# Pairwise-dot stage rebuilt around four-row matmuls with SBUF staging, and the Scalar engine's schedule adjusted to it

A Trainium2 kernel in raw Bass, reviewed for correctness before it was run.

## The reference

~~~python
import numpy as np
import jax
import jax.numpy as jnp
def _softmax(x, axis=-1):
    return jax.nn.softmax(x, axis=axis)
def _gelu(x):
    return jax.nn.gelu(x, approximate=True)
def _silu(x):
    return jax.nn.silu(x)
def _sigmoid(x):
    return jax.nn.sigmoid(x)
def _layernorm(x, axis=-1, eps=1e-05):
    m = jnp.mean(x, axis=axis, keepdims=True)
    v = jnp.var(x, axis=axis, keepdims=True)
    return (x - m) / jnp.sqrt(v + eps)
def _scatter_add(tgt, idx, src, axis=0):
    return tgt.at[idx].add(src)
def _segment_sum(src, seg, n):
    return jax.ops.segment_sum(src, seg, n)
kernel_name = 'mk_dlrm_tower_d1_rec_r8_786a94'
def setup_inputs(seed: int=0):
    np.random.seed(seed)
    _w = jnp.asarray
    def _rec_inputs():
        import jax
        import jax.numpy as jnp
        _tk = jax.random.key(seed)
        dense_ctx = jax.random.normal(jax.random.fold_in(_tk, 190), (2048, 16), jnp.float32)
        ids = jnp.stack([jax.random.randint(jax.random.fold_in(_tk, 200 + f), (2048,), 0, v, jnp.int32) for f, v in enumerate([12500, 12500, 125000, 12500, 1000, 1250, 1250, 12500, 1250, 12500, 1250, 1250, 12500, 1000, 1250, 12500, 1250, 12500, 1000, 1000, 1250, 1000, 1000, 1000, 1250, 1250, 1250])], axis=1)
        tbl_0 = 0.05 * jax.random.normal(jax.random.fold_in(_tk, 500 + 0), (12500, 128), jnp.float32)
        tbl_1 = 0.05 * jax.random.normal(jax.random.fold_in(_tk, 500 + 1), (12500, 128), jnp.float32)
        tbl_2 = 0.05 * jax.random.normal(jax.random.fold_in(_tk, 500 + 2), (125000, 128), jnp.float32)
        tbl_3 = 0.05 * jax.random.normal(jax.random.fold_in(_tk, 500 + 3), (12500, 128), jnp.float32)
        tbl_4 = 0.05 * jax.random.normal(jax.random.fold_in(_tk, 500 + 4), (1000, 128), jnp.float32)
        tbl_5 = 0.05 * jax.random.normal(jax.random.fold_in(_tk, 500 + 5), (1250, 128), jnp.float32)
        tbl_6 = 0.05 * jax.random.normal(jax.random.fold_in(_tk, 500 + 6), (1250, 128), jnp.float32)
        tbl_7 = 0.05 * jax.random.normal(jax.random.fold_in(_tk, 500 + 7), (12500, 128), jnp.float32)
        tbl_8 = 0.05 * jax.random.normal(jax.random.fold_in(_tk, 500 + 8), (1250, 128), jnp.float32)
        tbl_9 = 0.05 * jax.random.normal(jax.random.fold_in(_tk, 500 + 9), (12500, 128), jnp.float32)
        tbl_10 = 0.05 * jax.random.normal(jax.random.fold_in(_tk, 500 + 10), (1250, 128), jnp.float32)
        tbl_11 = 0.05 * jax.random.normal(jax.random.fold_in(_tk, 500 + 11), (1250, 128), jnp.float32)
        tbl_12 = 0.05 * jax.random.normal(jax.random.fold_in(_tk, 500 + 12), (12500, 128), jnp.float32)
        tbl_13 = 0.05 * jax.random.normal(jax.random.fold_in(_tk, 500 + 13), (1000, 128), jnp.float32)
        tbl_14 = 0.05 * jax.random.normal(jax.random.fold_in(_tk, 500 + 14), (1250, 128), jnp.float32)
        tbl_15 = 0.05 * jax.random.normal(jax.random.fold_in(_tk, 500 + 15), (12500, 128), jnp.float32)
        tbl_16 = 0.05 * jax.random.normal(jax.random.fold_in(_tk, 500 + 16), (1250, 128), jnp.float32)
        tbl_17 = 0.05 * jax.random.normal(jax.random.fold_in(_tk, 500 + 17), (12500, 128), jnp.float32)
        tbl_18 = 0.05 * jax.random.normal(jax.random.fold_in(_tk, 500 + 18), (1000, 128), jnp.float32)
        tbl_19 = 0.05 * jax.random.normal(jax.random.fold_in(_tk, 500 + 19), (1000, 128), jnp.float32)
        tbl_20 = 0.05 * jax.random.normal(jax.random.fold_in(_tk, 500 + 20), (1250, 128), jnp.float32)
        tbl_21 = 0.05 * jax.random.normal(jax.random.fold_in(_tk, 500 + 21), (1000, 128), jnp.float32)
        tbl_22 = 0.05 * jax.random.normal(jax.random.fold_in(_tk, 500 + 22), (1000, 128), jnp.float32)
        tbl_23 = 0.05 * jax.random.normal(jax.random.fold_in(_tk, 500 + 23), (1000, 128), jnp.float32)
        tbl_24 = 0.05 * jax.random.normal(jax.random.fold_in(_tk, 500 + 24), (1250, 128), jnp.float32)
        tbl_25 = 0.05 * jax.random.normal(jax.random.fold_in(_tk, 500 + 25), (1250, 128), jnp.float32)
        tbl_26 = 0.05 * jax.random.normal(jax.random.fold_in(_tk, 500 + 26), (1250, 128), jnp.float32)
        _rk = jax.random.fold_in(_tk, 7)
        W_top1 = 0.0521996 * jax.random.normal(jax.random.fold_in(_tk, 801), (367, 512), jnp.float32)
        W_top2 = 0.0441942 * jax.random.normal(jax.random.fold_in(_tk, 802), (512, 256), jnp.float32)
        W_top3 = 0.0625 * jax.random.normal(jax.random.fold_in(_tk, 803), (256, 1), jnp.float32)
        b_top1 = jnp.zeros((512,), jnp.float32)
        b_top2 = jnp.zeros((256,), jnp.float32)
        return (dense_ctx, ids, tbl_0, tbl_1, tbl_2, tbl_3, tbl_4, tbl_5, tbl_6, tbl_7, tbl_8, tbl_9, tbl_10, tbl_11, tbl_12, tbl_13, tbl_14, tbl_15, tbl_16, tbl_17, tbl_18, tbl_19, tbl_20, tbl_21, tbl_22, tbl_23, tbl_24, tbl_25, tbl_26, W_top1, b_top1, W_top2, b_top2, W_top3)
    dense_ctx, ids, tbl_0, tbl_1, tbl_2, tbl_3, tbl_4, tbl_5, tbl_6, tbl_7, tbl_8, tbl_9, tbl_10, tbl_11, tbl_12, tbl_13, tbl_14, tbl_15, tbl_16, tbl_17, tbl_18, tbl_19, tbl_20, tbl_21, tbl_22, tbl_23, tbl_24, tbl_25, tbl_26, W_top1, b_top1, W_top2, b_top2, W_top3 = _rec_inputs()
    def _L0_rec_setup():
        import jax, jax.numpy as jnp
        import numpy as np
        def _tri_indices(num_feas):
            return np.array([i * num_feas + j for j in range(1, num_feas) for i in range(j)], dtype=np.int32)
        key = jax.random.key(seed)
        batch, num_feas, embed_dim = (2048, 27, 128)
        inputs = jax.random.normal(key, (batch, num_feas, embed_dim), dtype=jnp.float32)
        return {'inputs': inputs, 'num_feas': num_feas}
    _L0_rec_all = _L0_rec_setup()
    _L0_rec_in = {k: v for k, v in _L0_rec_all.items() if k in ()}
    del _L0_rec_all
    return {'dense_ctx': dense_ctx, 'ids': ids, 'tbl_0': tbl_0, 'tbl_1': tbl_1, 'tbl_2': tbl_2, 'tbl_3': tbl_3, 'tbl_4': tbl_4, 'tbl_5': tbl_5, 'tbl_6': tbl_6, 'tbl_7': tbl_7, 'tbl_8': tbl_8, 'tbl_9': tbl_9, 'tbl_10': tbl_10, 'tbl_11': tbl_11, 'tbl_12': tbl_12, 'tbl_13': tbl_13, 'tbl_14': tbl_14, 'tbl_15': tbl_15, 'tbl_16': tbl_16, 'tbl_17': tbl_17, 'tbl_18': tbl_18, 'tbl_19': tbl_19, 'tbl_20': tbl_20, 'tbl_21': tbl_21, 'tbl_22': tbl_22, 'tbl_23': tbl_23, 'tbl_24': tbl_24, 'tbl_25': tbl_25, 'tbl_26': tbl_26, 'W_top1': W_top1, 'b_top1': b_top1, 'W_top2': W_top2, 'b_top2': b_top2, 'W_top3': W_top3}
def reference(dense_ctx, ids, tbl_0, tbl_1, tbl_2, tbl_3, tbl_4, tbl_5, tbl_6, tbl_7, tbl_8, tbl_9, tbl_10, tbl_11, tbl_12, tbl_13, tbl_14, tbl_15, tbl_16, tbl_17, tbl_18, tbl_19, tbl_20, tbl_21, tbl_22, tbl_23, tbl_24, tbl_25, tbl_26, W_top1, b_top1, W_top2, b_top2, W_top3):
    import jax
    import jax.numpy as jnp
    def _L0_rec_ref(inputs, num_feas):
        import jax, jax.numpy as jnp
        import numpy as np
        def _tri_indices(num_feas):
            return np.array([i * num_feas + j for j in range(1, num_feas) for i in range(j)], dtype=np.int32)
        dot = jnp.einsum('bnd,bmd->bnm', inputs, inputs)
        idx = jnp.asarray(_tri_indices(num_feas))
        flat = dot.reshape(inputs.shape[0], num_feas * num_feas)
        return flat[:, idx]
    e = jnp.stack([tbl_0[ids[:, 0]], tbl_1[ids[:, 1]], tbl_2[ids[:, 2]], tbl_3[ids[:, 3]], tbl_4[ids[:, 4]], tbl_5[ids[:, 5]], tbl_6[ids[:, 6]], tbl_7[ids[:, 7]], tbl_8[ids[:, 8]], tbl_9[ids[:, 9]], tbl_10[ids[:, 10]], tbl_11[ids[:, 11]], tbl_12[ids[:, 12]], tbl_13[ids[:, 13]], tbl_14[ids[:, 14]], tbl_15[ids[:, 15]], tbl_16[ids[:, 16]], tbl_17[ids[:, 17]], tbl_18[ids[:, 18]], tbl_19[ids[:, 19]], tbl_20[ids[:, 20]], tbl_21[ids[:, 21]], tbl_22[ids[:, 22]], tbl_23[ids[:, 23]], tbl_24[ids[:, 24]], tbl_25[ids[:, 25]], tbl_26[ids[:, 26]]], axis=1)
    z = _L0_rec_ref(e, 27)
    z = z.reshape(z.shape[0], -1)
    h = jnp.concatenate([z, dense_ctx], axis=1)
    h = jnp.maximum(h @ W_top1 + b_top1, 0.0)
    h = jnp.maximum(h @ W_top2 + b_top2, 0.0)
    y = h @ W_top3
    return y
_drawn_inputs = setup_inputs
def setup_inputs(seed=0):
    import zlib
    import numpy as np
    out = dict(_drawn_inputs(seed))
    spreads = {'b_top1': (0.0, 0.1), 'b_top2': (0.0, 0.1)}
    factors = {}
    for name, (base, spread) in spreads.items():
        noise = np.random.default_rng([zlib.crc32(name.encode()), seed]).standard_normal(out[name].shape)
        drawn = base * np.exp(spread * noise) if base else spread * noise
        out[name] = jnp.asarray(drawn.astype(out[name].dtype))
    for name, factor in factors.items():
        out[name] = (out[name] * factor).astype(out[name].dtype)
    return out
~~~

## The kernel before

This version passed the check below.

~~~python
from contextlib import ExitStack
import concourse.bass as bass
from concourse import mybir
P = 128
F32 = mybir.dt.float32
F32R = mybir.dt.float32r
I32 = mybir.dt.int32
ALU = mybir.AluOpType
ACT = mybir.ActivationFunctionType
ONE_HOT = (4, 13, 18, 19, 21, 22, 23)
ROWS = 125
def feature_order(feats):
    return [f for f in range(feats) if f not in ONE_HOT] + list(ONE_HOT)
def chunking(feats):
    half = (feats - 1) // 2
    per_chunk = -(-feats // 3)
    return half, per_chunk
def w1_rows(feats, dense):
    half, per_chunk = chunking(feats)
    order = feature_order(feats)
    pairs = feats * (feats - 1) // 2
    rows = []
    for i in range(feats):
        rows.append(pairs + i if i < dense else -2 if i == dense else -1)
        for k in range(1, half + 1):
            a, b = sorted((order[i], order[(i + k) % feats]))
            rows.append(b * (b - 1) // 2 + a)
    return rows
def dlrm_tower(nc, dense, idx_rows, ids_hot, tables, w1, w2, b2, w3, y):
    T, FEATS = idx_rows.shape[1:]
    D = tables[0].shape[1]
    DENSE = dense.shape[2]
    KR, KC, H1 = w1.shape
    C2 = w3.shape[1]
    H2 = C2 * P
    C1 = H1 // P
    TILE = P
    HALF, PER_CHUNK = chunking(FEATS)
    assert D == P and FEATS == 2 * HALF + 1 and KC * PER_CHUNK == FEATS and KR == PER_CHUNK * (HALF + 1)
    GATHERED = [f for f in range(FEATS) if f not in ONE_HOT]
    GF = len(GATHERED)
    O = len(ONE_HOT)
    QUAD = 4
    QUADS = -(-GF // QUAD)
    EB = 3
    HT = 2
    HALVES = T // HT
    HN = HT * TILE
    TB = 2 * HT
    PITCH = 28
    CH = [tables[f].shape[0] // ROWS for f in ONE_HOT]
    AT = [sum(CH[:o]) for o in range(O + 1)]
    GROUP = 2
    GROUPS = [c // GROUP for c in CH]
    GAT = [sum(GROUPS[:o]) for o in range(O + 1)]
    GH = GAT[O]
    SLOTS = 8
    BANKS = 3
    J = 4
    GROUPS32 = TILE // J
    PER_BANK = GROUPS32 // 2
    WRAP = HALF
    FROWS = FEATS + WRAP
    YB = 4
    assert all(tables[f].shape[0] == ROWS * c and c % GROUP == 0 for f, c in zip(ONE_HOT, CH))
    assert len(set(CH)) == 1
    SPLIT = 112
    def quad(q):
        return range(q * QUAD, min(GF, (q + 1) * QUAD))
    def plan(t):
        h, odd = divmod(t, HT)
        hots = []
        if h + 1 < HALVES:
            hots = [("hot", h + 1, o) for o in range(O * odd // HT, O * (odd + 1) // HT)]
        rest = [(kind, t - 1) for kind in ("flat", "layer1", "layer2", "layer3")] if t > 0 else []
        out = []
        for q in range(QUADS):
            out.append(("quad", t, q))
            out += hots[len(hots) * q // QUADS:len(hots) * (q + 1) // QUADS]
            out += rest[q:q + 1]
        return out
    PLANS = [plan(t) for t in range(T)]
    HOT0 = [("hot", 0, o) for o in range(O)]
    USE = {step: u for u, step in enumerate(
        HOT0 + [step for p in PLANS for step in p if step[0] in ("quad", "hot")])}
    TURNED = {step: i + 1 for i, step in enumerate(s for s in USE if s[0] == "quad")}
    def hots_of(t):
        return [step for step in PLANS[t] if step[0] == "hot"] if t < T else []
    ctx = ExitStack()
    with ctx:
        def sb(name, shape, dt=F32):
            return ctx.enter_context(nc.sbuf_tensor(name, shape, dt))
        def ps(name, shape):
            return ctx.enter_context(nc.psum_tensor(name, shape, F32))
        def sem(name):
            return ctx.enter_context(nc.semaphore(name))
        idx = sb("idx", [P, T, FEATS], I32)
        dense_sb = sb("dense_sb", [P, T, FEATS])
        emb = sb("emb", [P, EB, GF, D])
        tbl = sb("tbl", [P, 2, AT[O], D], F32R)
        ids = sb("ids", [P, 2, O, HN], I32)
        one_hot = sb("one_hot", [P, SLOTS, GROUP, HN], F32R)
        row_i = sb("row_i", [P, 1], I32)
        minus_row = sb("minus_row", [P, 1])
        embT = sb("embT", [P, TB, TILE, PITCH])
        flat = sb("flat", [P, FROWS, 32])
        pairs = sb("pairs", [P, 2, FEATS, HALF + 1])
        flatT = sb("flatT", [P, 2, KC, TILE])
        h1T = sb("h1T", [P, C1, TILE])
        h2T = sb("h2T", [P, C2, TILE])
        y_sb = sb("y_sb", [1, 2, YB * TILE])
        w1_sb = sb("w1_sb", [P, KC, H1])
        w2_sb = sb("w2_sb", [P, C1, H2])
        w3_sb = sb("w3_sb", [P, C2])
        b2_sb = sb("b2_sb", [P, C2])
        ident = sb("ident", [P, P])
        embT_feats = embT[:, :, :, :].rearrange("p t c f -> p t f c")
        raw_space = embT[:, HT:TB, :, :].rearrange("p t c f -> p (t c f)")
        raw_at = [AT[o] * D for o in range(O + 1)]
        assert raw_at[O] <= HT * TILE * PITCH
        embT_ps = [ps(f"embT_ps{i}", [P, 512]) for i in range(BANKS)]
        gram_ps = ps("gram_ps", [P, 2, 512])
        flat_ps = ps("flat_ps", [P, 512])
        h1_ps = ps("h1_ps", [P, 512])
        out_ps = ps("out_ps", [P, 512])
        def by_column(c0, c1):
            view = gram_ps[:, :, 0:PER_BANK * FEATS].rearrange("p b (g c) -> p c b g", c=FEATS)
            return view[:, c0:c1, :, :]
        def ring():
            whole = flat[:, :, :]
            return bass.AP(whole.tensor, whole.offset + 32, [list(whole.ap[0]), [33, FEATS], [32, HALF]])
        ident_zeroed = sem("ident_zeroed")
        ident_ready = sem("ident_ready")
        rows_numbered = sem("rows_numbered")
        minus_row_ready = sem("minus_row_ready")
        gram_zeroed = sem("gram_zeroed")
        ones_set = sem("ones_set")
        idx_first = sem("idx_first")
        idx_rest = sem("idx_rest")
        staged = [sem(f"staged{o}") for o in range(O)]
        high_ready = sem("high_ready")
        low_ready = sem("low_ready")
        ids_loaded = [sem(f"ids_loaded{b}") for b in range(2)]
        ids_relative = sem("ids_relative")
        hot_built = sem("hot_built")
        hot_used = sem("hot_used")
        weights_loaded = sem("weights_loaded")
        dense_loaded = sem("dense_loaded")
        gathered = [[sem(f"gathered{b}_{q}") for q in range(QUADS)] for b in range(EB)]
        turned = sem("turned")
        embT_ready = sem("embT_ready")
        dotted = sem("dotted")
        flat_filled = sem("flat_filled")
        dense_placed = sem("dense_placed")
        pairs_ready = sem("pairs_ready")
        flat_turned = sem("flat_turned")
        flatT_ready = sem("flatT_ready")
        h1_summed = sem("h1_summed")
        h1_ready = sem("h1_ready")
        h2_summed = sem("h2_summed")
        h2_ready = sem("h2_ready")
        y_summed = sem("y_summed")
        y_ready = sem("y_ready")
        y_stored = [sem(f"y_stored{b}") for b in range(2)]
        WEIGHTS = 16 * 4
        block = ctx.enter_context(nc.Block())
        def store(sp, b):
            sp.wait_ge(y_ready, YB * (b + 1))
            sp.dma_start(y[b * YB * TILE:(b + 1) * YB * TILE, :].rearrange("n a -> a n"),
                         y_sb[0:1, b % 2, :]).then_inc(y_stored[b % 2], 16)
        @block.sync
        def _(sp):
            def load_ids(h):
                if h >= 2:
                    sp.wait_ge(hot_built, GH * (h - 1))
                src = ids_hot[:, h * HN:(h + 1) * HN].unsqueeze(0).to_broadcast([P, O, HN])
                sp.dma_start(ids[:, h % 2, :, :], src).then_inc(ids_loaded[h % 2], 16)
            def load_table(o):
                rows = tables[ONE_HOT[o]].rearrange("(p c) d -> p (c d)", p=ROWS)
                for a, b in ((0, SPLIT), (SPLIT, ROWS)):
                    sp.dma_start(raw_space[a:b, raw_at[o]:raw_at[o + 1]], rows[a:b, :]).then_inc(staged[o], 16)
            sp.dma_start(idx[:, 0, :], idx_rows[:, 0, :]).then_inc(idx_first, 16)
            load_table(0)
            load_ids(0)
            for o in range(1, O):
                load_table(o)
            sp.dma_start(idx[:, 1:T, :], idx_rows[:, 1:T, :]).then_inc(idx_rest, 16)
            sp.dma_start(w1_sb[0:KR, :, :], w1).then_inc(weights_loaded, 16)
            sp.dma_start(w2_sb[:, :, :], w2.rearrange("(k p) n -> p k n", p=P)).then_inc(weights_loaded, 16)
            sp.dma_start(w3_sb[:, :], w3).then_inc(weights_loaded, 16)
            sp.dma_start(b2_sb[:, :], b2).then_inc(weights_loaded, 16)
            sp.wait_ge(ones_set, 1)
            sp.dma_start(dense_sb[:, :, 0:DENSE], dense).then_inc(dense_loaded, 16)
            load_ids(1)
            stored = 0
            for h in range(2, HALVES):
                load_ids(h)
                if h * HT >= (stored + 1) * YB + 2 * HT:
                    store(sp, stored)
                    stored += 1
            for b in range(stored, T // YB):
                store(sp, b)
            for b in range(2):
                sp.wait_ge(y_stored[b], 16 * (T // YB // 2))
        @block.gpsimd
        def _(pool):
            pool.memset(ident[:, :], 0.0).then_inc(ident_zeroed, 1)
            pool.wait_ge(ident_zeroed, 1)
            pool.affine_select(out=ident[:, :], in_=ident[:, :], compare_op=ALU.not_equal, fill=1.0, base=0,
                               pattern=[[-1, P]], channel_multiplier=1).then_inc(ident_ready, 1)
            pool.iota(row_i[:, :], pattern=[[0, 1]], base=0, channel_multiplier=-CH[0]).then_inc(rows_numbered, 1)
            for t in range(T):
                if t == 0:
                    pool.wait_ge(idx_first, 16)
                elif t == 1:
                    pool.wait_ge(idx_rest, 16)
                for q in range(QUADS):
                    if t >= EB:
                        pool.wait_ge(turned, TURNED["quad", t - EB, q])
                    for s in quad(q):
                        f = GATHERED[s]
                        pool.indirect_dma_start(
                            emb[:, t % EB, s, :], None, tables[f][:, :],
                            bass.IndirectOffsetOnAxis(ap=idx[:, t, f:f + 1], axis=0),
                        ).then_inc(gathered[t % EB][q], 16)
        @block.tensor
        def _(pe):
            def bank_of(step):
                u = USE[step]
                if u >= BANKS:
                    pe.wait_ge(embT_ready, u - BANKS + 1)
                return embT_ps[u % BANKS]
            def read_table(h, o):
                out = bank_of(("hot", h, o))
                if h == 0:
                    pe.wait_ge(low_ready, o + 1)
                for i in range(GROUPS[o]):
                    k = h * GH + GAT[o] + i
                    pe.wait_ge(hot_built, k + 1)
                    for c in range(GROUP):
                        chunk = i * GROUP + c
                        for part in range(2):
                            mm = pe.matmul(out[:, 0:HN], tbl[0:ROWS, part, AT[o] + chunk, :],
                                           one_hot[0:ROWS, k % SLOTS, c, :],
                                           start=(chunk == 0 and part == 0),
                                           stop=(chunk == CH[o] - 1 and part == 1))
                    mm.then_inc(hot_used, 1)
            def turn(t, q):
                pe.wait_ge(gathered[t % EB][q], 16 * len(quad(q)) * (t // EB + 1))
                out = bank_of(("quad", t, q))
                for i, s in enumerate(quad(q)):
                    mm = pe.transpose(out[:, i * P:(i + 1) * P], emb[:, t % EB, s, :], ident[:, :])
                mm.then_inc(turned, 1)
            def dots(t):
                pe.wait_ge(embT_ready, USE["quad", t, QUADS - 1] + 1)
                if t == 0:
                    pe.wait_ge(gram_zeroed, 1)
                else:
                    pe.wait_ge(flat_filled, 2 * t)
                for g in range(GROUPS32):
                    b, at = divmod(g, PER_BANK)
                    for j in range(J):
                        rows = embT[:, t % TB, j * GROUPS32 + g, 0:FEATS]
                        mm = pe.matmul(gram_ps[32 * j:32 * j + FEATS, b, at * FEATS:(at + 1) * FEATS], rows, rows,
                                       start=True, stop=True)
                mm.then_inc(dotted, 1)
            def turn_flat(t):
                pe.wait_ge(pairs_ready, t + 1)
                pe.wait_ge(dense_placed, t + 1)
                if t > 0:
                    pe.wait_ge(flatT_ready, t)
                rows = pairs[:, t % 2, :, :].rearrange("p i n -> p (i n)")
                for k in range(KC):
                    mm = pe.transpose(flat_ps[0:KR, k * TILE:(k + 1) * TILE], rows[:, k * KR:(k + 1) * KR], ident[:, :])
                mm.then_inc(flat_turned, 1)
            def layer1(t):
                pe.wait_ge(flatT_ready, t + 1)
                if t == 0:
                    pe.wait_ge(weights_loaded, WEIGHTS)
                else:
                    pe.wait_ge(h1_ready, t)
                for c in range(C1):
                    for k in range(KC):
                        mm = pe.matmul(h1_ps[:, c * TILE:(c + 1) * TILE], w1_sb[0:KR, k, c * P:(c + 1) * P],
                                       flatT[0:KR, t % 2, k, :], start=(k == 0), stop=(k == KC - 1))
                mm.then_inc(h1_summed, 1)
            def layer2(t):
                pe.wait_ge(h1_ready, t + 1)
                if t > 0:
                    pe.wait_ge(y_ready, t)
                for c in range(C2):
                    for k in range(C1):
                        mm = pe.matmul(out_ps[:, c * TILE:(c + 1) * TILE], w2_sb[:, k, c * P:(c + 1) * P],
                                       h1T[:, k, :], start=(k == 0), stop=(k == C1 - 1))
                mm.then_inc(h2_summed, 1)
            def layer3(t):
                pe.wait_ge(h2_ready, C2 * (t + 1))
                for k in range(C2):
                    mm = pe.matmul(out_ps[0:1, C2 * TILE:(C2 + 1) * TILE], w3_sb[:, k:k + 1], h2T[:, k, :],
                                   start=(k == 0), stop=(k == C2 - 1))
                mm.then_inc(y_summed, 1)
            pe.wait_ge(ident_ready, 1)
            for _, h, o in HOT0:
                read_table(h, o)
            for t in range(T):
                for step in PLANS[t]:
                    if step[0] == "quad":
                        turn(t, step[2])
                    elif step[0] == "hot":
                        read_table(step[1], step[2])
                    elif step[0] == "flat":
                        turn_flat(step[1])
                    elif step[0] == "layer1":
                        layer1(step[1])
                    elif step[0] == "layer2":
                        layer2(step[1])
                    else:
                        layer3(step[1])
                dots(t)
            turn_flat(T - 1)
            layer1(T - 1)
            layer2(T - 1)
            layer3(T - 1)
        @block.vector
        def _(dve):
            def split_low(o):
                at = slice(AT[o], AT[o + 1])
                raw = raw_space[0:ROWS, raw_at[o]:raw_at[o + 1]].rearrange("p (c d) -> p c d", d=D)
                dve.wait_ge(high_ready, o + 1)
                dve.tensor_tensor(tbl[0:ROWS, 1, at, :], raw, tbl[0:ROWS, 0, at, :].bitcast(F32),
                                  ALU.subtract).then_inc(low_ready, 1)
            def build(h, o):
                dve.wait_ge(ids_relative, h + 1)
                for i in range(GROUPS[o]):
                    k = h * GH + GAT[o] + i
                    if k >= SLOTS:
                        dve.wait_ge(hot_used, k - SLOTS + 1)
                    for c in range(GROUP):
                        done = dve.tensor_scalar(one_hot[0:ROWS, k % SLOTS, c, :],
                                                 ids[0:ROWS, h % 2, o, :].bitcast(F32),
                                                 float(i * GROUP + c), None, ALU.is_equal)
                    done.then_inc(hot_built, 1)
            def place_dense(t):
                if t == 0:
                    dve.wait_ge(dense_loaded, 16)
                if t >= 2:
                    dve.wait_ge(flat_turned, t - 1)
                dve.tensor_copy(pairs[:, t % 2, :, 0], dense_sb[:, t, :]).then_inc(dense_placed, 1)
            def fill_flat(t):
                dve.wait_ge(dotted, t + 1)
                if t > 0:
                    dve.wait_ge(pairs_ready, t)
                dve.transpose(flat[:, 0:FEATS, :], by_column(0, FEATS)).then_inc(flat_filled, 1)
                dve.transpose(flat[:, FEATS:FROWS, :], by_column(0, WRAP)).then_inc(flat_filled, 1)
            dve.memset(dense_sb[:, :, DENSE + 1:FEATS], 0.0)
            dve.memset(dense_sb[:, :, DENSE:DENSE + 1], 1.0).then_inc(ones_set, 1)
            dve.memset(gram_ps[:, :, :], 0.0).then_inc(gram_zeroed, 1)
            for o in range(O):
                split_low(o)
                build(0, o)
            for step in hots_of(0):
                build(*step[1:])
            for t in range(T):
                ahead = hots_of(t + 1)
                if ahead:
                    build(*ahead[0][1:])
                fill_flat(t)
                place_dense(t)
                for step in ahead[1:]:
                    build(*step[1:])
        @block.scalar
        def _(act):
            def split_high(o):
                raw = raw_space[0:ROWS, raw_at[o]:raw_at[o + 1]].rearrange("p (c d) -> p c d", d=D)
                act.wait_ge(staged[o], 32)
                act.copy(tbl[0:ROWS, 0, AT[o]:AT[o + 1], :], raw).then_inc(high_ready, 1)
            def prepare(h):
                act.wait_ge(ids_loaded[h % 2], 16 * (h // 2 + 1))
                of = ids[0:ROWS, h % 2, :, :]
                act.activation(of.bitcast(F32), of, ACT.Identity,
                               bias=minus_row[0:ROWS, :]).then_inc(ids_relative, 1)
            def copy_hot(h, o):
                act.wait_ge(hot_used, h * GH + GAT[o + 1])
                at = h % 2 * HT
                act.copy(embT_feats[:, at:at + HT, GF + o, :],
                         embT_ps[USE["hot", h, o] % BANKS][:, 0:HN].rearrange("p (t c) -> p t c", t=HT),
                         ).then_inc(embT_ready, 1)
            def copy_quad(t, q):
                n = len(quad(q))
                act.wait_ge(turned, TURNED["quad", t, q])
                act.copy(embT_feats[:, t % TB, quad(q)[0]:quad(q)[0] + n, :],
                         embT_ps[USE["quad", t, q] % BANKS][:, 0:n * P].rearrange("p (f c) -> p f c", f=n),
                         ).then_inc(embT_ready, 1)
            def copy_ring(t):
                act.wait_ge(flat_filled, 2 * (t + 1))
                if t >= 2:
                    act.wait_ge(flat_turned, t - 1)
                act.copy(pairs[:, t % 2, :, 1:HALF + 1], ring()).then_inc(pairs_ready, 1)
            def copy_flat(t):
                act.wait_ge(flat_turned, t + 1)
                act.copy(flatT[0:KR, t % 2, :, :],
                         flat_ps[0:KR, 0:KC * TILE].rearrange("p (k c) -> p k c", k=KC)).then_inc(flatT_ready, 1)
            def relu1(t):
                act.wait_ge(h1_summed, t + 1)
                act.activation(h1T[:, :, :], h1_ps[:, 0:C1 * TILE].rearrange("p (k c) -> p k c", k=C1),
                               ACT.Relu).then_inc(h1_ready, 1)
            def relu2(t):
                act.wait_ge(h2_summed, t + 1)
                for c in range(C2):
                    act.activation(h2T[:, c, :], out_ps[:, c * TILE:(c + 1) * TILE], ACT.Relu,
                                   bias=b2_sb[:, c:c + 1]).then_inc(h2_ready, 1)
            def copy_y(t):
                act.wait_ge(y_summed, t + 1)
                b = t // YB
                if b >= 2:
                    act.wait_ge(y_stored[b % 2], 16 * (b // 2))
                act.copy(y_sb[0:1, b % 2, t % YB * TILE:(t % YB + 1) * TILE],
                         out_ps[0:1, C2 * TILE:(C2 + 1) * TILE]).then_inc(y_ready, 1)
            act.wait_ge(rows_numbered, 1)
            act.copy(minus_row[:, :], row_i[:, :]).then_inc(minus_row_ready, 1)
            act.wait_ge(minus_row_ready, 1)
            split_high(0)
            prepare(0)
            for o in range(1, O):
                split_high(o)
                copy_hot(0, o - 1)
            copy_hot(0, O - 1)
            act.wait_ge(low_ready, O)
            act.wait_ge(weights_loaded, WEIGHTS)
            for t in range(T):
                if t % HT == 0:
                    h = t // HT
                    if h + 1 < HALVES:
                        prepare(h + 1)
                    if h > 0:
                        act.wait_ge(dotted, t)
                for step in PLANS[t]:
                    if step[0] == "quad":
                        copy_quad(t, step[2])
                        if t > 0 and step[2] == 0:
                            copy_ring(t - 1)
                    elif step[0] == "hot":
                        copy_hot(step[1], step[2])
                    elif step[0] == "flat":
                        copy_flat(step[1])
                    elif step[0] == "layer1":
                        relu1(step[1])
                    elif step[0] == "layer2":
                        relu2(step[1])
                    else:
                        copy_y(step[1])
            copy_ring(T - 1)
            copy_flat(T - 1)
            relu1(T - 1)
            relu2(T - 1)
            copy_y(T - 1)
def kernel(**inputs):
    import numpy as np
    import concourse.bacc as bacc
    from concourse.bass_utils import run_bass_kernel_spmd
    arrays = {name: np.ascontiguousarray(a) for name, a in inputs.items()}
    batch, feats = arrays["ids"].shape
    ids, dense = arrays.pop("ids"), arrays.pop("dense_ctx")
    arrays["idx_rows"] = np.ascontiguousarray(ids.reshape(-1, P, feats).transpose(1, 0, 2))
    arrays["ids_hot"] = np.ascontiguousarray(ids.T[list(ONE_HOT)])
    arrays["dense_rows"] = np.ascontiguousarray(dense.reshape(-1, P, dense.shape[1]).transpose(1, 0, 2))
    w1, b1 = arrays.pop("W_top1"), arrays.pop("b_top1")
    rows = np.concatenate([w1, np.zeros_like(b1)[None], b1[None]])
    half, per_chunk = chunking(feats)
    order = [len(w1) if r == -1 else len(w1) + 1 if r == -2 else r for r in w1_rows(feats, dense.shape[1])]
    arrays["W1_ring"] = np.ascontiguousarray(
        rows[order].reshape(-1, per_chunk * (half + 1), w1.shape[1]).transpose(1, 0, 2))
    for name in ("b_top2", "W_top3"):
        arrays[name] = np.ascontiguousarray(arrays[name].reshape(-1, P).T)
    nc = bacc.Bacc("TRN2", target_bir_lowering=False, num_devices=1)
    ap = {name: nc.dram_tensor(f"in_{name}", a.shape, mybir.dt.from_np(a.dtype), kind="ExternalInput").ap()
          for name, a in arrays.items()}
    y = nc.dram_tensor("out_y", (batch, 1), F32, kind="ExternalOutput").ap()
    dlrm_tower(nc, ap["dense_rows"], ap["idx_rows"], ap["ids_hot"], [ap[f"tbl_{f}"] for f in range(feats)],
               ap["W1_ring"], ap["W_top2"], ap["b_top2"], ap["W_top3"], y)
    r = run_bass_kernel_spmd(nc, [{f"in_{name}": a for name, a in arrays.items()}], core_ids=[0])
    return r.results[0]["out_y"]
~~~

## The change

The pairwise dots are computed four batch rows at a time: one 128-column stationary operand holds four rows of 32 padded features, so each tile needs 32 matmuls instead of 128. The diagonal blocks are wanted, so the host reorders the ids so that row 32j+g sits at place 4g+j, and each block lands in its own partition quadrant. The Scalar engine drains two PSUM banks in eight fills per tile into `dots_sb`, and the Vector engine transposes each quadrant from there. `EB` and `SLOTS` shrink to make room for the wider `embT` and for `dots_sb`.

~~~diff
--- before.py
+++ after.py
@@ -41,25 +41,26 @@
     GF = len(GATHERED)
     O = len(ONE_HOT)
     QUAD = 4
     QUADS = -(-GF // QUAD)
-    EB = 3
+    EB = 2
     HT = 2
     HALVES = T // HT
     HN = HT * TILE
     TB = 2 * HT
-    PITCH = 28
+    PITCH = 32
     CH = [tables[f].shape[0] // ROWS for f in ONE_HOT]
     AT = [sum(CH[:o]) for o in range(O + 1)]
     GROUP = 2
     GROUPS = [c // GROUP for c in CH]
     GAT = [sum(GROUPS[:o]) for o in range(O + 1)]
     GH = GAT[O]
-    SLOTS = 8
+    SLOTS = 4
     BANKS = 3
     J = 4
     GROUPS32 = TILE // J
-    PER_BANK = GROUPS32 // 2
+    PER_BANK = 4
+    FILLS = GROUPS32 // PER_BANK
     WRAP = HALF
     FROWS = FEATS + WRAP
     YB = 4
     assert all(tables[f].shape[0] == ROWS * c and c % GROUP == 0 for f, c in zip(ONE_HOT, CH))
@@ -102,8 +103,9 @@
         one_hot = sb("one_hot", [P, SLOTS, GROUP, HN], F32R)
         row_i = sb("row_i", [P, 1], I32)
         minus_row = sb("minus_row", [P, 1])
         embT = sb("embT", [P, TB, TILE, PITCH])
+        dots_sb = sb("dots_sb", [P, GROUPS32, J, FEATS])
         flat = sb("flat", [P, FROWS, 32])
         pairs = sb("pairs", [P, 2, FEATS, HALF + 1])
         flatT = sb("flatT", [P, 2, KC, TILE])
         h1T = sb("h1T", [P, C1, TILE])
@@ -122,19 +124,18 @@
         gram_ps = ps("gram_ps", [P, 2, 512])
         flat_ps = ps("flat_ps", [P, 512])
         h1_ps = ps("h1_ps", [P, 512])
         out_ps = ps("out_ps", [P, 512])
-        def by_column(c0, c1):
-            view = gram_ps[:, :, 0:PER_BANK * FEATS].rearrange("p b (g c) -> p c b g", c=FEATS)
-            return view[:, c0:c1, :, :]
+        def by_column(j, c0, c1):
+            return dots_sb[32 * j:32 * (j + 1), :, j, c0:c1].rearrange("p g c -> p c g")
         def ring():
             whole = flat[:, :, :]
             return bass.AP(whole.tensor, whole.offset + 32, [list(whole.ap[0]), [33, FEATS], [32, HALF]])
         ident_zeroed = sem("ident_zeroed")
         ident_ready = sem("ident_ready")
         rows_numbered = sem("rows_numbered")
         minus_row_ready = sem("minus_row_ready")
-        gram_zeroed = sem("gram_zeroed")
+        pads_zeroed = sem("pads_zeroed")
         ones_set = sem("ones_set")
         idx_first = sem("idx_first")
         idx_rest = sem("idx_rest")
         staged = [sem(f"staged{o}") for o in range(O)]
@@ -149,8 +150,9 @@
         gathered = [[sem(f"gathered{b}_{q}") for q in range(QUADS)] for b in range(EB)]
         turned = sem("turned")
         embT_ready = sem("embT_ready")
         dotted = sem("dotted")
+        dots_ready = sem("dots_ready")
         flat_filled = sem("flat_filled")
         dense_placed = sem("dense_placed")
         pairs_ready = sem("pairs_ready")
         flat_turned = sem("flat_turned")
@@ -252,19 +254,20 @@
                     mm = pe.transpose(out[:, i * P:(i + 1) * P], emb[:, t % EB, s, :], ident[:, :])
                 mm.then_inc(turned, 1)
             def dots(t):
                 pe.wait_ge(embT_ready, USE["quad", t, QUADS - 1] + 1)
-                if t == 0:
-                    pe.wait_ge(gram_zeroed, 1)
-                else:
-                    pe.wait_ge(flat_filled, 2 * t)
-                for g in range(GROUPS32):
-                    b, at = divmod(g, PER_BANK)
-                    for j in range(J):
-                        rows = embT[:, t % TB, j * GROUPS32 + g, 0:FEATS]
-                        mm = pe.matmul(gram_ps[32 * j:32 * j + FEATS, b, at * FEATS:(at + 1) * FEATS], rows, rows,
-                                       start=True, stop=True)
-                mm.then_inc(dotted, 1)
+                if t < TB:
+                    pe.wait_ge(pads_zeroed, 1 if t < HT else 2)
+                for n in range(FILLS):
+                    use = FILLS * t + n
+                    if use >= 2:
+                        pe.wait_ge(dots_ready, use - 1)
+                    for g in range(n * PER_BANK, (n + 1) * PER_BANK):
+                        four = embT[:, t % TB, J * g:J * (g + 1), :]
+                        at = g % PER_BANK * J * FEATS
+                        mm = pe.matmul(gram_ps[:, use % 2, at:at + J * FEATS], four.rearrange("p j f -> p (j f)"),
+                                       four[:, :, 0:FEATS], start=True, stop=True)
+                    mm.then_inc(dotted, 1)
             def turn_flat(t):
                 pe.wait_ge(pairs_ready, t + 1)
                 pe.wait_ge(dense_placed, t + 1)
                 if t > 0:
@@ -346,19 +349,23 @@
                 if t >= 2:
                     dve.wait_ge(flat_turned, t - 1)
                 dve.tensor_copy(pairs[:, t % 2, :, 0], dense_sb[:, t, :]).then_inc(dense_placed, 1)
             def fill_flat(t):
-                dve.wait_ge(dotted, t + 1)
+                dve.wait_ge(dots_ready, FILLS * (t + 1))
                 if t > 0:
                     dve.wait_ge(pairs_ready, t)
-                dve.transpose(flat[:, 0:FEATS, :], by_column(0, FEATS)).then_inc(flat_filled, 1)
-                dve.transpose(flat[:, FEATS:FROWS, :], by_column(0, WRAP)).then_inc(flat_filled, 1)
+                for j in range(J):
+                    rows = flat[32 * j:32 * (j + 1), :, :]
+                    dve.transpose(rows[:, 0:FEATS, :], by_column(j, 0, FEATS))
+                    dve.transpose(rows[:, FEATS:FROWS, :], by_column(j, 0, WRAP)).then_inc(flat_filled, 1)
             dve.memset(dense_sb[:, :, DENSE + 1:FEATS], 0.0)
             dve.memset(dense_sb[:, :, DENSE:DENSE + 1], 1.0).then_inc(ones_set, 1)
-            dve.memset(gram_ps[:, :, :], 0.0).then_inc(gram_zeroed, 1)
+            dve.memset(embT[:, 0:HT, :, FEATS:PITCH], 0.0).then_inc(pads_zeroed, 1)
             for o in range(O):
                 split_low(o)
                 build(0, o)
+            dve.wait_ge(low_ready, O)
+            dve.memset(embT[:, HT:TB, :, FEATS:PITCH], 0.0).then_inc(pads_zeroed, 1)
             for step in hots_of(0):
                 build(*step[1:])
             for t in range(T):
                 ahead = hots_of(t + 1)
@@ -390,10 +397,19 @@
                 act.wait_ge(turned, TURNED["quad", t, q])
                 act.copy(embT_feats[:, t % TB, quad(q)[0]:quad(q)[0] + n, :],
                          embT_ps[USE["quad", t, q] % BANKS][:, 0:n * P].rearrange("p (f c) -> p f c", f=n),
                          ).then_inc(embT_ready, 1)
+            def copy_dots(t):
+                if t > 0:
+                    act.wait_ge(flat_filled, J * t)
+                for n in range(FILLS):
+                    use = FILLS * t + n
+                    act.wait_ge(dotted, use + 1)
+                    act.copy(dots_sb[:, n * PER_BANK:(n + 1) * PER_BANK, :, :],
+                             gram_ps[:, use % 2, 0:PER_BANK * J * FEATS].rearrange(
+                                 "p (g j c) -> p g j c", g=PER_BANK, j=J)).then_inc(dots_ready, 1)
             def copy_ring(t):
-                act.wait_ge(flat_filled, 2 * (t + 1))
+                act.wait_ge(flat_filled, J * (t + 1))
                 if t >= 2:
                     act.wait_ge(flat_turned, t - 1)
                 act.copy(pairs[:, t % 2, :, 1:HALF + 1], ring()).then_inc(pairs_ready, 1)
             def copy_flat(t):
@@ -431,14 +447,12 @@
                 if t % HT == 0:
                     h = t // HT
                     if h + 1 < HALVES:
                         prepare(h + 1)
-                    if h > 0:
-                        act.wait_ge(dotted, t)
                 for step in PLANS[t]:
                     if step[0] == "quad":
                         copy_quad(t, step[2])
-                        if t > 0 and step[2] == 0:
+                        if t > 0 and step[2] == 1:
                             copy_ring(t - 1)
                     elif step[0] == "hot":
                         copy_hot(step[1], step[2])
                     elif step[0] == "flat":
@@ -448,8 +462,9 @@
                     elif step[0] == "layer2":
                         relu2(step[1])
                     else:
                         copy_y(step[1])
+                copy_dots(t)
             copy_ring(T - 1)
             copy_flat(T - 1)
             relu1(T - 1)
             relu2(T - 1)
@@ -460,10 +475,11 @@
     from concourse.bass_utils import run_bass_kernel_spmd
     arrays = {name: np.ascontiguousarray(a) for name, a in inputs.items()}
     batch, feats = arrays["ids"].shape
     ids, dense = arrays.pop("ids"), arrays.pop("dense_ctx")
-    arrays["idx_rows"] = np.ascontiguousarray(ids.reshape(-1, P, feats).transpose(1, 0, 2))
-    arrays["ids_hot"] = np.ascontiguousarray(ids.T[list(ONE_HOT)])
+    turned = ids.reshape(-1, 4, P // 4, feats).transpose(0, 2, 1, 3)
+    arrays["idx_rows"] = np.ascontiguousarray(turned.reshape(-1, P, feats).transpose(1, 0, 2))
+    arrays["ids_hot"] = np.ascontiguousarray(turned.reshape(batch, feats).T[list(ONE_HOT)])
     arrays["dense_rows"] = np.ascontiguousarray(dense.reshape(-1, P, dense.shape[1]).transpose(1, 0, 2))
     w1, b1 = arrays.pop("W_top1"), arrays.pop("b_top1")
     rows = np.concatenate([w1, np.zeros_like(b1)[None], b1[None]])
     half, per_chunk = chunking(feats)
~~~

## The check

The check is the build for the chip, then a run in the instruction-level simulator with its race detector on. The run must end, and the outputs must be finite and agree with the reference within bounds. The ways it can end:

A. it passes
B. a data race: two accesses to the same memory (SBUF, PSUM or DRAM) that nothing orders, a PSUM bank conflict among them
C. a semaphore race: a wait that different increments can meet, or an increment or clear that is not ordered with a wait and can change what the wait sees
D. deadlock or hang: instructions wait on each other for ever, whether the build finds the cycle, the simulator stops, or the run times out
E. NaN or inf turns up in an output or on the way
F. wrong values: finite, but they differ from the reference by more than the check allows
G. a read of memory that was never written or still holds another tile's data, or an access out of bounds
H. the build refuses the kernel: no space, an operand or instruction that the hardware rules do not allow, or a check of the builder such as low-precision accumulation
I. the chip stops the program with an error

## The review, before the run

**Order of steps on Tensor and Scalar (least trusted).** `plan` is unchanged: for each q it appends the quad, then a share of hots, then `rest[q:q+1]`. `rest[0]` is `("flat", t-1)`, so "flat" comes after quad 0 and before quad 1. For t = 1 there are 4 hots and the q = 0 share is `hots[0:0]`. `PLANS[1]` therefore starts quad(1,0), flat(0), quad(1,1).

- Scalar now runs `copy_ring(t - 1)` under `step[2] == 1`, after `copy_quad(1,1)`.
- Before that it meets "flat": `copy_flat(0)` does `act.wait_ge(flat_turned, 1)`.
- `flat_turned` is incremented only by Tensor's `turn_flat(0)`, which first does `pe.wait_ge(pairs_ready, t + 1)`, that is 1.
- `pairs_ready` is incremented only by `copy_ring(0)`, which lies behind `copy_flat(0)` on Scalar's in-order stream.

This is a cycle. In the old code, `step[2] == 0` put the ring copy ahead of "flat".

The other engines cannot break it. Vector finishes `fill_flat(0)` and `place_dense(0)`. It then stops in `build(1,4)`, whose k = 44 needs `hot_used` ≥ 41 while the count is 28 + 12 = 40. Pool stops at t = 3, q = 1, wanting `turned` ≥ 7 with 6 reached. Sync waits for `hot_built` ≥ 56.

**Tile 0 reaches that point.** With `SLOTS = 4`, each build waits for the previous table's groups, which Tensor reads without needing a later build. Hots of half 1 in `PLANS[0]` proceed, then `dots(0)`, `copy_dots(0)` and `fill_flat(0)`.

**gram_ps.** Fill `use` writes bank `use % 2` after `dots_ready` ≥ use−1, which means fill use−2 has been copied. Scalar waits `dotted` ≥ use+1. Eight increments per tile match `FILLS * (t + 1)`. Reader and writer are on different banks. Columns end at 4·108 = 432 ≤ 512. Every matmul is its own start/stop group.

**dots_sb and flat.** `copy_dots(t)` waits `flat_filled` ≥ 4t. Each quadrant's second transpose increments and the unmarked first one precedes it on the same in-order engine, the style `build` already uses. `flat` reuse is held by `pairs_ready` ≥ t.

**embT reuse.** The dropped `act.wait_ge(dotted, t)` is covered: `copy_dots(t-1)` has waited for `dotted` ≥ 8t before iteration t starts.

**Pads.** Stationary columns 27..31 are zeroed. Tiles 0 and 1 wait `pads_zeroed` ≥ 1, tiles 2 and 3 wait ≥ 2. The second memset overlaps the raw table space, but follows `dve.wait_ge(low_ready, O)`, which follows the staging DMAs and Scalar's reads through `high_ready`. Feature writes are byte-disjoint from the pads.

**Layout.** Place 4g+j holds original row 32j+g. The wanted block is at partitions 32j+f, columns 27j+c, and the transpose gives `flat[32j+g, c, f]`. Dense rows and y keep the original order, so values are right.

**Space and operands.** SBUF comes to about 212.4 KB per partition against about 213.0 KB (208 KiB, by the Trainium skill's "SBUF — State Buffer"). That is tight but fits. PSUM is still 8 banks. `raw_at[O]` = 7168 ≤ 8192. The moving operand is 3-D (4×27) against a flat 108-column output. The counts match, and no shown rule forbids it.

**Numerics.** The dots remain fp32, and the off-diagonal blocks are never read by the transposes.

Chances: A 2%, B 2%, C 1%, D 89%, E 0%, F 1%, G 1%, H 4%, I 0%.

Forecast: D

## The result

The version deadlocked.

~~~text
DeadlockException: Deadlock detected!
simulate(): machine quiescent with 25 timeline(s) still parked — deadlock:
  core 0 I-1432: parked on SemWait { wait: SyncWait { sync_type: semaphore, id: 140, ant_name: Some("pairs_ready"), wait_mode: sem_ge_imm, wait_value: Some(1), wait_reg: None }, receive_overhead_ns: 12 }
  core 0 I-308: parked on SemWait { wait: SyncWait { sync_type: semaphore, id: 134, ant_name: Some("turned"), wait_mode: sem_ge_imm, wait_value: Some(7), wait_reg: None }, receive_overhead_ns: 8 }
  core 0 I-4158: parked on SemWait { wait: SyncWait { sync_type: semaphore, id: 121, ant_name: Some("hot_used"), wait_mode: sem_ge_imm, wait_value: Some(41), wait_reg: None }, receive_overhead_ns: 7 }
  core 0 I-4159: parked on DeviceAcquire { device: Engine { engine: DVE, component: WAIT_STAGE }, role: OTHER, parts: DeviceParts { mask: 65535, mode: 0 } }
  core 0 I-4161: parked on DeviceAcquire { device: Engine { engine: DVE, component: WAIT_STAGE }, role: OTHER, parts: DeviceParts { mask: 65535, mode: 0 } }
  core 0 I-4162: parked on DeviceAcquire { device: Engine { engine: DVE, component: WAIT_STAGE }, role: OTHER, parts: DeviceParts { mask: 65535, mode: 0 } }
  core 0 I-4164: parked on DeviceAcquire { device: Engine { engine: DVE, component: WAIT_STAGE }, role: OTHER, parts: DeviceParts { mask: 65535, mode: 0 } }
  core 0 I-4165: parked on DeviceAcquire { device: Engine { engine: DVE, component: WAIT_STAGE }, role: OTHER, parts: DeviceParts { mask: 65535, mode: 0 } }
  core 0 I-4167: parked on DeviceAcquire { device: Engine { engine: DVE, component: WAIT_STAGE }, role: OTHER, parts: DeviceParts { mask: 65535, mode: 0 } }
  core 0 I-4168: parked on DeviceAcquire { device: Engine { engine: DVE, component: WAIT_STAGE }, role: OTHER, parts: DeviceParts { mask: 65535, mode: 0 } }
  core 0 I-4170: parked on DeviceAcquire { device: Engine { engine: DVE, component: WAIT_STAGE }, role: OTHER, parts: DeviceParts { mask: 65535, mode: 0 } }
  core 0 I-4994: parked on SemWait { wait: SyncWait { sync_type: semaphore, id: 141, ant_name: Some("flat_turned"), wait_mode: sem_ge_imm, wait_value: Some(1), wait_reg: None }, receive_overhead_ns: 8 }
  core 0 I-4996: parked on DeviceAcquire { device: Engine { engine: Activation, component: WAIT_STAGE }, role: OTHER, parts: DeviceParts { mask: 65535, mode: 0 } }
  core 0 I-4998: parked on DeviceAcquire { device: Engine { engine: Activation, component: WAIT_STAGE }, role: OTHER, parts: DeviceParts { mask: 65535, mode: 0 } }
[cut]
~~~

## The repair

A later version passed the same check. Against the failing version:

~~~diff
--- before.py
+++ after.py
@@ -78,7 +78,7 @@
         for q in range(QUADS):
             out.append(("quad", t, q))
             out += hots[len(hots) * q // QUADS:len(hots) * (q + 1) // QUADS]
-            out += rest[q:q + 1]
+            out += rest[q - 1:q] if q > 0 else []
         return out
     PLANS = [plan(t) for t in range(T)]
     HOT0 = [("hot", 0, o) for o in range(O)]
~~~

## Why

**The lines that cause it.** `copy_ring` was moved from `step[2] == 0` to `if t > 0 and step[2] == 1:`, while `plan` kept `out += rest[q:q + 1]`. The first entry of `rest` is `("flat", t - 1)`, so it is emitted right after quad 0. `PLANS[1]` begins quad(1,0), flat(0), quad(1,1), because the share of hots at q = 0 is `hots[0:0]`.

**Code order on Scalar, t = 1.** Scalar runs `copy_quad(1, 0)`, then `copy_flat(0)`, then `copy_quad(1, 1)`, then `copy_ring(0)`. `copy_flat(0)` begins with `act.wait_ge(flat_turned, t + 1)`, which is 1.

**Code order on Tensor, t = 1.** Tensor runs `turn(1, 0)`, then `turn_flat(0)`. `turn_flat(0)` begins with `pe.wait_ge(pairs_ready, t + 1)`, also 1, and increments `flat_turned` only at its end.

**Who waits for whom.** Scalar, in `copy_flat(0)`, waits for Tensor to finish `turn_flat(0)`. Tensor waits there for `pairs_ready`, which only `copy_ring` increments, first in `copy_ring(0)`. That call stands later in Scalar's own stream, behind the parked `copy_flat(0)`, so neither count can ever reach 1.

**The message.** Its parked waits fit this position.

- `pairs_ready` ≥ 1 is Tensor in `turn_flat(0)`. `fill_flat(1)` has the same wait, but Vector has not come that far.
- `flat_turned` ≥ 1 is Scalar in `copy_flat(0)`. The other lines that wait for 1, in `place_dense(2)` and `copy_ring(2)`, lie later in their streams.
- `turned` ≥ 7 is Pool at t = 3, q = 1, which needs `TURNED["quad", 1, 1]`. The five quads of tile 0 and one of tile 1 give 6.
- `hot_used` ≥ 41 is Vector in `build(1, 4)`: k = 28 + 16 = 44, and 44 − 4 + 1 = 41. Tensor has read 28 + 12 = 40 groups.

The Pool and Vector waits are consequences. Tensor would satisfy both further on in `PLANS[1]`. The printed `DeviceAcquire` lines, on the wait stages of DVE and Activation, add no further semaphore to the cycle.

**The repair.** Its only change is `out += rest[q - 1:q] if q > 0 else []`. "flat" now follows quad 1, and `layer1`, `layer2` and `layer3` follow quads 2, 3 and 4. With `QUADS` = 5 all four steps still find a place.

On Scalar, `copy_quad(1, 1)` and `copy_ring(0)` now precede `copy_flat(0)`. `copy_ring(0)` itself waits for `flat_filled` ≥ 4. Vector supplies that from `fill_flat(0)`, which waits for the eight `dots_ready` increments of `copy_dots(0)`, at the end of tile 0 on Scalar. `build(1, 3)`, ahead of it on Vector, waits for `hot_used` up to 40, which Tensor reaches in tile 0. The cycle is gone.

This is a cure: no wait was removed or weakened. `USE` and `TURNED` count only quads and hots, whose order is unchanged, so banks and counts stay the same.

The passing version keeps the whole change, the moved `copy_ring` included: the four-row matmuls, `dots_sb`, the pads, the id reordering, `EB = 2` and `SLOTS = 4`. Apart from that move under the old `plan`, none of it causes the deadlock.

**Not settled.** Putting the ring copy back at `step[2] == 0` would also place it ahead of "flat"; this is not run. The list of parked timelines is cut, so Sync's expected wait for `hot_built` ≥ 56 is counted from the code and not seen.

## On a chip

It would hang a chip too: each engine runs its own instruction stream, and the two semaphore waits can never be met, so the run would end in a timeout. This rests on the code and on the Trainium skill's "Debugging Trainium Hangs", which lists an unsatisfiable set of semaphore waits among the causes of a kernel hang; no chip run is shown.

## The review in hindsight

The review was right, in letter and in cause. The step that decided it was expanding the unchanged `plan` for t = 1: "`PLANS[1]` therefore starts quad(1,0), flat(0), quad(1,1)". It then placed the moved `copy_ring(t - 1)` on that list and found it behind `copy_flat(0)` on Scalar.

It also followed the other engines to their stopping points. The predicted `hot_used` ≥ 41 and `turned` ≥ 7 both appear in the tool's message, beside `pairs_ready` ≥ 1 and `flat_turned` ≥ 1.

Its findings on space, operands, pads, layout and bank order agree with the repaired version, which keeps all of that code and passed. The evidence shows no flaw in it.

## What to carry to other kernels

When a call moves within one engine's stream and the step order comes from a shared plan, write out the first trips of that plan for every engine that follows it. For each wait, find the increments it cannot do without. If the chain of needs of one of them leads back to a later place in the waiter's own stream, the program hangs even though every count is right. A moved producer step must stay ahead of the step whose partner on another engine needs it, so a call that moves past that step needs the plan changed too, and the new order traced again.
